# A change to a kernel

A Trainium2 kernel in raw Bass for eight cores. Each change is traced through the code before it is run; then its result is given, and at the end why.

## The inputs

From the reference program:

~~~python
kernel_name = 'mk_seq_postln_d1_jaxref_2048_64ac91'
~~~

The reference program's inputs, by name, type and shape, before any split over the cores:

~~~text
L0_attn_x: float32 [1, 8192, 2048]
L0_attn_Wq: float32 [2048, 2048]
L0_attn_Wk: float32 [2048, 2048]
L0_attn_Wv: float32 [2048, 2048]
L0_attn_Wo: float32 [2048, 2048]
L0_attn_dog_params: float32 [32, 7]
L0_attn_sinks: float32 [32]
L0_ffn_weight: float32 [2048, 2048]
L0_ffn_lora_A: float32 [8, 16, 2048]
L0_ffn_lora_B: float32 [8, 2048, 16]
L0_ffn_router_w: float32 [8, 2048]
~~~

## The kernel

This version passes the check below. Parts that the changes do not touch are left out, as marked.

~~~python
import numpy as np
import contextlib
import concourse.bass as bass
import concourse.mybir as mybir
from concourse.bass_utils import run_bass_kernel_spmd
F32 = mybir.dt.float32
BF16 = mybir.dt.bfloat16
ALU = mybir.AluOpType
ACT = mybir.ActivationFunctionType
NCORES = 8
DM = 2048
TOWN = 1024
NPAIR = 16
NSTEP = 64
NI = 16
# ... lines 16 to 25 left out
def by_dma(u, hh):
    if hh == 0:
        return u % 2 == 1 and 8 <= u < 104
    return 4 <= u < 120
def by_array(m):
    return [(u, hh) for u in (2 * m, 2 * m + 1) for hh in range(2) if not by_dma(u, hh)]
def pv_steps():
    due, at = [], {}
    for m in range(NSTEP + 1):
        if due and m >= due[0][0]:
            at[m] = due.pop(0)[1:]
        if m < NSTEP:
            pr, n, j = split(m)
# ... lines 39 to 51 stand in the diff
            units.append(("v", pr // 2, 6))
        if pr < 15:
# ... lines 54 to 75 stand in the diff
NWO = len(WOUT)
for _g in range(8):
# ... lines 78 to 84 stand in the diff
COPY_V = {x: n + 1 for n, x in enumerate(x for x in ARRAY_TR if not (x[0] >= 120 and x[0] % 2))}
COPY_S = {x: n + 1 for n, x in enumerate(x for x in ARRAY_TR if x[0] >= 120 and x[0] % 2)}
FFN_ORDER = [(t, 0) for t in range(4)] + [(0, 1), (1, 1)]
FFN_ORDER += [(t, oc) for oc in range(1, 4) for t in range(4)][2:]
FFN_ORDER += [(4, 0), (4, 1)]
FFN_ORDER += [(t, oc) for t in range(4, 8) for oc in range(4)
              if (t, oc) not in ((4, 0), (4, 1), (7, 3))]
FFN_ORDER += [(7, 3), (7, 4)]
FFN_NO = {x: n + 1 for n, x in enumerate(FFN_ORDER)}
def build_program(nc):
    x_in = nc.dram_tensor("xt", [3 * 128, NI * 512], F32, kind="ExternalInput")
    xr_in = nc.dram_tensor("xr", [TOWN, DM], F32, kind="ExternalInput")
    wq_in = nc.dram_tensor("wq", [NPAIR * 128, NI * 128], F32, kind="ExternalInput")
    wk_in = nc.dram_tensor("wk", [NPAIR * 128, NI * 128], F32, kind="ExternalInput")
    wv_in = nc.dram_tensor("wv", [8 * 128, NI * 256], F32, kind="ExternalInput")
    wo_in = nc.dram_tensor("wo", [4 * 128, NI * 512], F32, kind="ExternalInput")
    wt_in = nc.dram_tensor("wt", [4 * 128, NI * 512], F32, kind="ExternalInput")
    ar_in = nc.dram_tensor("ar", [128, NI * 136], F32, kind="ExternalInput")
# ... lines 103 to 109 left out
    sb = nc.alloc_sbuf_tensor("sb", [128, NB], BF16)
# ... lines 111 to 113 left out
    def take(n):
        off = top[0]
        top[0] += (n + 15) // 16 * 16
        assert top[0] <= NB, top[0]
        return off
    XT = [take(8192) for _ in range(3)]
    AT = take(16384)
    WO0 = take(8192)
    LATE0 = top[0]
    WK, WQ = [0, 0], [0, 0]
    WK[0], WQ[0] = take(2048), take(2048)
    WK[1], WQ[1] = take(2048), take(2048)
    WV = [take(4096) for _ in range(2)]
    LATE1 = top[0]
    KT = [take(1536) for _ in range(2)]
    QT = [take(1024) for _ in range(2)]
    VS = [take(3072) for _ in range(2)]
    PB = [[take(642) for _ in range(PBN[0])], [take(642) for _ in range(PBN[1])]]
    PT = [[take(2560) for _ in range(2)] for _ in range(2)]
    BI = [[take(2 * 640) for _ in range(2)] for _ in range(2)]
    TB = [[take(2 * 640) for _ in range(2)] for _ in range(2)]
    SX = [take(2 * 642) for _ in range(2)]
# ... lines 136 to 138 left out
    NSK = take(2 * 32)
    STA = [take(2 * 8) for _ in range(4)]
    LNS = [take(2 * 40) for _ in range(8)]
    DGP = SX[1]
    SETUP = PT[0][0]
    WO = [WO0] + XT
    R1 = [WV[0], WK[0], WV[1], WK[1]] + [LATE1 + 4096 * t for t in range(4)]
    WT = [LATE1 + 16384, WO0, XT[0], XT[1]]
# ... lines 147 to 152 left out
    assert LATE0 + 16384 <= LATE1 and RTS[1] + 128 <= LATE2
    def b(off, *dims, row=0, rows=128):
        return bass.AP(sb, row * NB + off, [[NB, rows]] + [list(d) for d in dims])
    def f(off, *dims, row=0, rows=128):
        return bass.AP(sf, row * NF + off // 2, [[NF, rows]] + [list(d) for d in dims])
    ctx = contextlib.ExitStack()
    psP = ctx.enter_context(nc.psum_tensor("psP", [128, 512], F32))
    psV = ctx.enter_context(nc.psum_tensor("psT", [128, 512], F32))
    psT = psV.bitcast(BF16)
    psS = [ctx.enter_context(nc.psum_tensor(f"psS{i}", [128, 1536], F32)) for i in range(2)]
    def p(t, off, *dims, row=0, rows=128):
        pitch = 1024 if t is psT else 1536 if t is psS[0] or t is psS[1] else 512
        return bass.AP(t, row * pitch + off, [[pitch, rows]] + [list(d) for d in dims])
    banks = [(psP, 0)] + [(psS[i // 3], 512 * (i % 3)) for i in range(6)]
    def bank(k, *dims, off=0):
        return p(banks[k][0], banks[k][1] + off, *dims)
# ... lines 169 to 175 stand in the diff
    d_bias = [[sem(f"d_bias{i}{h}") for h in range(2)] for i in range(2)]
    d_tr = [[[sem(f"d_tr{n}{h}{c}") for c in range(4)] for h in range(2)] for n in range(2)]
    d_wo = [[sem(f"d_wo{i}{q}") for q in range(4)] for i in range(4)]
    d_wt = [sem(f"d_wt{i}") for i in range(4)]
    d_ar, d_bt = sem("d_ar"), sem("d_bt")
    d_r = [sem(f"d_r{t}") for t in range(8)]
    d_yt = [sem(f"d_yt{t}") for t in range(8)]
    d_out = sem("d_out")
    s_proj, s_sc, s_tr, s_pv = sem("s_proj"), sem("s_sc"), sem("s_tr"), sem("s_pv")
    s_wo, s_rt, s_xt, s_ffn = sem("s_wo"), sem("s_rt"), sem("s_xt"), sem("s_ffn")
    s_par, s_flag, s_bm, s_rec, s_norm = (sem("s_par"), sem("s_flag"), sem("s_bm"),
                                          sem("s_rec"), sem("s_norm"))
    s_unv, s_add, s_stat, s_aggr, s_n1 = (sem("s_unv"), sem("s_add"), sem("s_stat"),
                                          sem("s_aggr"), sem("s_n1"))
    s_gate, s_scx, s_shift, s_n2v, s_huge = (sem("s_gate"), sem("s_scx"), sem("s_shift"),
                                             sem("s_n2v"), sem("s_huge"))
    s_parx, s_tab, s_sink, s_exp, s_ev = (sem("s_parx"), sem("s_tab"), sem("s_sink"),
                                          sem("s_exp"), sem("s_ev"))
    s_at, s_uns, s_log, s_rs, s_yb = (sem("s_at"), sem("s_uns"), sem("s_log"), sem("s_rs"),
                                      sem("s_yb"))
# ... lines 196 to 208 stand in the diff
        return d_wv[g % 2][q], 32 * (g // 2) + (16 if g % 2 == 0 else 32)
    def wo_at(oc, i):
        return d_wo[oc][i // 4], 64
    TR_DMA = {}
    for u in range(2 * NSTEP):
        for hh in range(2):
            if by_dma(u, hh):
                n, c = u // 4 % 2, u % 4
                TR_DMA[u, hh] = sum(1 for v in range(u % 8, u + 1, 8) if by_dma(v, hh)) * 16
    def tr_done(u, hh):
        if by_dma(u, hh):
            return d_tr[u // 4 % 2][hh][u % 4], TR_DMA[u, hh]
# ... lines 221 to 241 left out
    def tbank_before(m, done):
        for v, hh in reversed(by_array(m)[:done]):
            return (s_uns, COPY_S[v, hh]) if (v, hh) in COPY_S else (s_unv, COPY_V[v, hh])
        for k in range(m - 1, -1, -1):
            if k in PV_AT:
                return s_at, half(*PV_AT[k])
            for v, hh in reversed(by_array(k)):
                return (s_uns, COPY_S[v, hh]) if (v, hh) in COPY_S else (s_unv, COPY_V[v, hh])
        return None
    DST, TA, TU, GG = [SETUP + 2 * GW * k for k in range(4)]
    def col(k, n=1, step=1):
        return f(DGP + 2 * k, [step, n], rows=32)
    def row(off, c0=0, n=GW):
        return f(off + 2 * c0, [1, n], rows=32)
    z, mu = col(1, 2, 3), col(2, 2, 3)
    az, ez, dz, eq, lz, sp, ac, nb_, na1, ncc = (
        col(12, 2), col(14, 2), col(16, 2), col(18, 2), col(20, 2), col(22, 2), col(24, 2),
        col(26, 2), col(28), col(29))
# ... lines 260 to 267 stand in the diff
    STAT_NO = {x[1:3]: n + 1 for n, x in enumerate(WHOLE)}
    NSTAT = len(WHOLE)
    def tensor(t):
        held = {}
        free = dict.fromkeys(range(7))
        def need(at):
            if at is not None and held.get(at[0], 0) < at[1]:
                held[at[0]] = at[1]
                t.wait_ge(at[0], at[1])
        def project(unit, k):
            kind, a, c = unit[:3]
            if kind == "k":
# ... lines 280 to 286 stand in the diff
                                   b(XT[c] + i * 512, [1, 512]), start=(i == 0),
                                   stop=(i == NI - 1))
                    if i == NI - 1:
                        ins.then_inc(s_proj, 1)
                    yield 512
            elif kind == "q":
# ... lines 293 to 299 stand in the diff
                                   b(XT[c + 1] + i * 512, [1, 512]), start=(i == 0),
                                   stop=(i == NI - 1))
                    if i == NI - 1:
                        ins.then_inc(s_proj, 1)
                    yield 512
            elif kind == "v":
                for side in range(2):
                    blk, part = (c + side) // 4, (c + side) % 4
# ... lines 308 to 314 stand in the diff
                                       b(XT[blk] + i * 512 + part * 128, [1, 128]),
                                       b(WV[a % 2] + i * 256, [1, 256]), start=(i == 0),
                                       stop=(i == NI - 1))
                        if side == 1 and i == NI - 1:
                            ins.then_inc(s_proj, 1)
                        yield 256
            elif kind == "v1":
# ... lines 322 to 329 stand in the diff
                        ins.then_inc(s_proj, 1)
                    yield 256
            else:
                tt, oc, i0, i1 = unit[1:]
                for i in range(i0, i1):
                    if i % 4 == 0 or i == i0:
                        need(wo_at(oc, i))
                        need((s_at, half(min(i + 3, i1 - 1), tt // 4)))
                    if i == i0:
                        need(free[k])
                    ins = t.matmul(bank(k, [1, 512]), b(AT + i * 1024 + tt * 128, [1, 128]),
                                   b(WO[oc] + i * 512, [1, 512]), start=(i == i0),
                                   stop=(i == i1 - 1))
                    if i == i1 - 1:
                        ins.then_inc(s_wo, 1)
                    yield 512
                free[k] = (s_add, WOUT[unit])
                return
            free[k] = (s_ev, PROJ[unit])
        def run(live, cols=None):
            while live is not None and (cols is None or cols > 0):
                done = next(live, None)
                if done is None:
                    return
                if cols is not None:
                    cols -= done
        def in_turn(*lives):
# ... lines 357 to 366 stand in the diff
            need((s_ev, PROJ["k", pr, n + 1]))
            need((s_ev, PROJ["q", pr, n]))
            for which, base, c0, w in ((0, T0, 0, 384), (0, T0, 384, 256),
                                       (1, T1, 0, 256), (1, T1, 256, 384)):
                tile = n * 4 + 2 * j + which
                for hh in range(2):
                    need(free[1 + 3 * hh + (base + c0) // 512])
                    ins = t.matmul(
                        p(psS[hh], base + c0, [1, w]),
                        b(QT[pr % 2] + tile * 128, [1, 128], row=64 * hh, rows=64),
                        b(KT[pr % 2] + tile * 128 + c0, [1, w], row=64 * hh, rows=64),
                        start=True, stop=True, tile_position=(64 * hh, 0))
                    if which == 1:
                        ins.then_inc(s_sc, 1)
            for hh in range(2):
                free[1 + 3 * hh] = (s_bm, 4 * m + hh + 1)
                free[2 + 3 * hh] = free[3 + 3 * hh] = (s_bm, 4 * m + hh + 3)
        def transpose(m, turn):
            u, hh = by_array(m)[turn]
            t.wait_ge(s_norm, 2 * u + hh + 1)
            need(tbank_before(m, turn))
            for k in range(5):
                ins = t.transpose(p(psT, k * 128, [1, 128]),
                                  b(pslot(u, hh) + k * 128, [1, 128]), b(IDB, [1, 128]))
            ins.then_inc(s_tr, 1)
        def pv(pr, n, bank_free):
            g, u = pr // 2, pr * 8 + n * 4
            for c in range(4):
                for hh in range(2):
                    need(pt_done(u + c, hh))
            need(bank_free)
            for kb in (3, 4, 2, 5, 1, 6, 0, 7):
                c0, c1 = max(0, kb - 4), min(3, kb)
                need((s_ev, PROJ["v", g, n * 4 + kb]))
                for hh in range(2):
                    ins = t.matmul(
                        p(psV, c0 * 128, [1, (c1 - c0 + 1) * 128], row=64 * hh, rows=64),
                        b(VS[g % 2] + (n * 4 + kb) * 256 + ((2 * pr + hh) % 4) * 64, [1, 64]),
# ... lines 405 to 423 stand in the diff
            run(live)
# ... lines 425 to 431 stand in the diff
        spare = [2, 4, 5, 6, 1, 3, 0]
        for x in LATE[1:3]:
            k = spare.pop(0)
            run(project(x, k))
            spare.append(k)
        pv(15, 1, tbank_before(64, 0))
        for x in LATE[3:]:
            k = spare.pop(0)
            run(project(x, k))
            spare.append(k)
        for oc in range(4):
            for tt in range(4, 8):
                k = spare.pop(0)
                run(project(("wo", tt, oc, 0, 16), k))
                spare.append(k)
        def router(tt):
            k = spare.pop(0)
            need((d_ar, 16))
            need((d_yt[tt], 16))
            need(free[k])
            for i in range(NI):
                ins = t.matmul(bank(k, [1, 136]), b(AT + i * 1024 + tt * 128, [1, 128]),
                               b(ART + i * 136, [1, 136]), start=(i == 0), stop=(i == NI - 1))
            ins.then_inc(s_rt, 1)
            free[k] = (s_scx, tt + 1)
            spare.append(k)
        def low_transpose(tt):
            need((s_scx, tt + 1))
            need((s_se, tt) if tt else (s_at, 32))
            t.transpose(p(psT, 0, [1, 128]), b(SCX[tt % 4], [1, 128]),
                        b(IDB, [1, 128])).then_inc(s_xt, 1)
        def ffn(tt, oc, c0=0, w=512):
            k = spare.pop(0)
            need((d_wt[oc], 256))
            need((d_yt[tt], 16))
            need(free[k])
            for i in range(NI):
                t.matmul(bank(k, [1, w]), b(AT + i * 1024 + tt * 128, [1, 128]),
                         b(WT[oc] + i * 512 + c0, [1, w]), start=(i == 0), stop=False)
            return k
        def ffn_low(tt, oc, k, c0=0, w=512, slot=None):
            need((s_se, tt + 1))
            need((d_bt, 16))
            t.matmul(bank(k, [1, w]), b(SCT[tt], [1, 128]), b(BTT + oc * 512 + c0, [1, w]),
                     start=False, stop=True).then_inc(s_ffn, 1)
            free[k] = (s_add, rest_add_no(tt, oc if slot is None else slot))
            spare.append(k)
        for tt in range(4):
# ... lines 480 to 491 left out
        for x, k in zip(((2, 0), (3, 0), (0, 1), (1, 1)), on[2:]):
            ffn_low(*x, k)
        rest = [(tt, oc) for oc in range(1, 4) for tt in range(4)][2:]
        for idx, (tt, oc) in enumerate(rest):
            ffn_low(tt, oc, ffn(tt, oc))
            if idx in (1, 3, 5, 7):
                router(4 + idx // 2)
            if idx >= 8:
                low_transpose(idx - 4)
        for oc in range(2):
            k = ffn(4, oc)
            low_transpose(6 + oc)
            ffn_low(4, oc, k)
        for tt in range(4, 8):
            for oc in range(4):
                if (tt, oc) not in ((4, 0), (4, 1), (7, 3)):
                    ffn_low(tt, oc, ffn(tt, oc))
        ends = [ffn(7, 3, 0, 256), ffn(7, 3, 256, 256)]
# ... lines 510 to 517 stand in the diff
        v.tensor_tensor(az, az, z, ALU.min).then_inc(s_par, 1)
        v.wait_ge(s_parx, 1)
        v.tensor_scalar_add(dz, ez, 1.0).then_inc(s_par, 1)
        v.wait_ge(s_parx, 2)
        v.tensor_scalar_add(dz, dz, -1.0).then_inc(s_par, 1)
        v.wait_ge(s_par, 4)
        v.tensor_single_scalar(eq, dz, 0.0, ALU.is_equal).then_inc(s_par, 1)
        v.wait_ge(s_par, 5)
        v.tensor_tensor(dz, dz, eq, ALU.add).then_inc(s_par, 1)
        v.wait_ge(s_par, 6)
        v.tensor_tensor(lz, lz, eq, ALU.add).then_inc(s_par, 1)
        v.wait_ge(s_par, 7)
        v.reciprocal(dz, dz).then_inc(s_par, 1)
        v.wait_ge(s_par, 8)
        v.tensor_tensor(lz, lz, dz, ALU.mult).then_inc(s_par, 1)
        v.wait_ge(s_par, 9)
        v.tensor_tensor(lz, lz, ez, ALU.mult).then_inc(s_par, 1)
        v.wait_ge(s_par, 10)
        v.scalar_tensor_tensor(out=sp, in0=z, scalar=0.0, in1=lz, op0=ALU.max,
                               op1=ALU.add).then_inc(s_par, 1)
        v.wait_ge(s_par, 11)
        v.tensor_scalar_mul(sp, sp, SQ2).then_inc(s_par, 1)
        v.wait_ge(s_par, 12)
        v.reciprocal(ac, sp).then_inc(s_par, 1)
# ... lines 542 to 547 stand in the diff
        v.wait_ge(d_cid, 16)
        v.tensor_scalar(flg, f(CID, [1, 1]), 0.0, BIG, ALU.is_equal, ALU.mult).then_inc(s_flag, 1)
        v.wait_ge(s_parx, 4)
        v.wait_ge(s_par, 16)
        v.tensor_scalar(row(GG), row(TA), na1, ncc, ALU.mult, ALU.add).then_inc(s_par, 1)
        v.wait_ge(s_par, 17)
        v.wait_ge(s_parx, 6)
        v.scalar_tensor_tensor(out=row(GG), in0=row(TU), scalar=col(3), in1=row(GG),
                               op0=ALU.mult, op1=ALU.add).then_inc(s_par, 1)
        v.wait_ge(s_par, 18)
        v.memset(row(GG, 0, 128), BIG).then_inc(s_par, 1)
        v.wait_ge(s_par, 19)
        v.memset(row(GG, 640, GW - 640), BIG).then_inc(s_par, 1)
        def bias_min(u, hh):
# ... lines 562 to 571 left out
            v.tensor_tensor_reduce(
                out=f(SX[hh], [1, 640]), in0=p(psS[hh], T1 if c % 2 else T0, [1, 640]),
                in1=f(table, [1, 640]), scale=1.0, scalar=f(NSK + 2 * (2 * pr + hh), [1, 1]),
# ... lines 575 to 591 left out
        def wo_add(x, k):
            tt, oc, i0, i1 = x[1:]
            rc = R1[tt] + oc * 1024
            v.wait_ge(s_wo, WOUT[x])
            v.wait_ge(d_r[tt], 16)
            if i0:
                v.wait_ge(s_add, WOUT["wo", tt, oc, 0, i0])
            v.tensor_tensor(f(rc, [1, 512]), bank(k, [1, 512]), f(rc, [1, 512]),
                            ALU.add).then_inc(s_add, 1)
            if i1 == NI:
                v.wait_ge(s_add, WOUT[x])
                v.bn_stats(f(LNS[tt] + 12 * oc, [1, 6]), f(rc, [1, 512])).then_inc(s_stat, 1)
        for m in range(NSTEP):
            u = 2 * m
            turns = by_array(m)
            for w in (u, u + 1):
                for hh in range(2):
                    bias_min(w, hh)
            normalise(u)
            if len(turns) == 1:
                normalise(u + 1)
            for w, hh in turns:
                if w == u + 1 and hh == 0:
# ... lines 615 to 623 stand in the diff
            v.wait_ge(s_stat, no)
            v.bn_aggr(f(ls + 60, [1, 2]), f(ls, [1, 6 * slots])).then_inc(s_aggr, 1)
        def norm1(tt):
            ls, no = LNS[tt], N1_NO[tt]
            aggregate(tt, STAT_NO[tt, 3], 4)
            v.wait_ge(s_rs, no)
            v.tensor_scalar(f(R1[tt], [1, DM]), f(R1[tt], [1, DM]), f(ls + 60, [1, 1]),
                            f(ls + 64, [1, 1]), ALU.subtract, ALU.mult).then_inc(s_n1, 1)
        def huge():
            for k in range(2):
                v.memset(f(RTS[k] + 32, [1, 8]), HUGE).then_inc(s_huge, 1)
        spare = [2, 4, 5, 6, 1, 3, 0]
        wo_add(LATE[0], 0)
        rest = LATE[1:] + [("wo", tt, oc, 0, 16) for oc in range(4) for tt in range(4, 8)]
        for n, x in enumerate(rest):
            k = spare.pop(0)
            wo_add(x, k)
            spare.append(k)
            if n == 1:
                v.wait_ge(s_at, 32)
                huge()
            if x[2] == 3:
                norm1(x[1])
        def gate(tt):
            k = spare.pop(0)
            rs, g0 = RTS[tt % 2], 9 * tt
            lg, mx, rep, mr, ex, wd = (f(rs + 16 * j, [1, 8]) for j in range(6))
            nm, dn = f(rs + 96, [1, 1]), f(rs + 98, [1, 1])
            v.wait_ge(s_rt, tt + 1)
            if tt >= 2:
                v.wait_ge(s_scx, tt - 1)
            v.tensor_copy(lg, bank(k, [1, 8])).then_inc(s_gate, 1)
            v.wait_ge(s_gate, g0 + 1)
            v.max(out=mx, in_=lg).then_inc(s_gate, 1)
            v.wait_ge(s_gate, g0 + 2)
            if tt < 2:
                v.wait_ge(s_huge, tt + 1)
            v.tensor_copy(f(rs + 32, [1, 2]), f(rs + 16, [1, 2])).then_inc(s_gate, 1)
# ... lines 662 to 678 left out
            v.tensor_tensor(b(SCX[tt % 4], [16, 8], [1, 16]), bank(k, [16, 8], [1, 16], off=8),
                            f(rs + 80, [1, 8], [0, 16]), ALU.mult).then_inc(s_scx, 1)
            spare.append(k)
        def ffn_add(tt, oc, k, c0=0, w=512, slot=None):
            slot = oc if slot is None else slot
            rc = R1[tt] + oc * 1024 + 2 * c0
            no = FFN_NO[tt, slot]
            v.wait_ge(s_ffn, no)
            v.wait_ge(s_n1, N1_NO[tt])
            v.tensor_tensor(f(rc, [1, w]), bank(k, [1, w]), f(rc, [1, w]),
                            ALU.add).then_inc(s_add, 1)
            v.wait_ge(s_add, NWO + no)
            v.bn_stats(f(LNS[tt] + 12 * slot, [1, 6]), f(rc, [1, w])).then_inc(s_stat, 1)
        def norm2(tt):
            ls = LNS[tt]
            aggregate(tt, NSTAT + FFN_NO[tt, 4 if tt == 7 else 3], 5 if tt == 7 else 4)
# ... lines 695 to 702 left out
        for tt in range(4):
            gate(tt)
        on = [spare.pop(0) for _ in range(4)]
        ffn_add(0, 0, on[0])
        spare.append(on[0])
        on.append(spare.pop(0))
        ffn_add(1, 0, on[1])
        spare.append(on[1])
        on.append(spare.pop(0))
        for x, k in zip(((2, 0), (3, 0), (0, 1), (1, 1)), on[2:]):
# ... lines 713 to 715 left out
        for idx, (tt, oc) in enumerate(rest):
            k = spare.pop(0)
# ... lines 718 to 723 left out
        for tt in range(4, 8):
            for oc in range(4):
                if (tt, oc) != (7, 3):
                    k = spare.pop(0)
# ... lines 728 to 731 left out
        ends = [spare.pop(0), spare.pop(0)]
# ... lines 733 to 735 left out
    def scalar(s):
# ... lines 737 to 748 left out
        def evacuate(unit, k):
            kind, a, c = unit[:3]
            s.wait_ge(s_proj, PROJ[unit])
            if kind == "k":
                if a >= 2 and c == 0:
                    s.wait_ge(s_sc, 16 * (a - 1))
                s.activation(b(KT[a % 2] + c * 512, [1, 512]), bank(k, [1, 512]),
                             ACT.Copy).then_inc(s_ev, 1)
            elif kind == "q":
                if a >= 2 and c == 0:
                    s.wait_ge(s_sc, 16 * (a - 1))
                s.activation(b(QT[a % 2] + c * 512 + 127, [128, 4], [-1, 128]),
                             bank(k, [128, 4], [1, 128]), ACT.Copy,
                             scale=-SCALE).then_inc(s_ev, 1)
            elif kind == "v":
                if a >= 2 and c == 0:
                    s.wait_ge(s_pv, half(2 * a - 3, 1))
                s.activation(b(VS[a % 2] + c * 256, [1, 512]), bank(k, [1, 512]),
                             ACT.Copy).then_inc(s_ev, 1)
            else:
                s.activation(b(VS[0] + c * 256, [1, 256]), bank(k, [1, 256]),
                             ACT.Copy).then_inc(s_ev, 1)
# ... lines 771 to 776 left out
        def new_tables(pr, c):
            if pr:
                s.wait_ge(s_bm, 2 * (8 * pr - 6 + c) + 2)
            if c == 0:
                s.wait_ge(s_flag, 3)
# ... lines 782 to 789 left out
        def exponent(u, hh):
            pr, n, c = u // 8, u // 4 % 2, u % 4
            st = STA[u % 4]
            if n == 0 and c == 0:
                if u:
                    s.wait_ge(s_exp, 2 * u + hh - 1)
                s.activation(f(SX[hh] + 2 * 640, [1, 1]), f(NSK + 2 * (2 * pr + hh), [1, 1]),
# ... lines 797 to 800 left out
            if slot_before[u, hh] is not None:
                at, no = tr_done(slot_before[u, hh], hh)
                s.wait_ge(at, no)
            s.activation(b(pslot(u, hh), [1, 641]), f(SX[hh], [1, 641]), ACT.Exp,
                         bias=f(st + 4 * hh + 2, [1, 1]), scale=-1.0,
                         accum_out=f(st + 8 + 2 * hh, [1, 1])).then_inc(s_exp, 1)
        def unload(u, hh):
            pr, n, c = u // 8, u // 4 % 2, u % 4
            s.wait_ge(s_tr, TR_NO[u, hh])
            s.wait_ge(s_pv, half(pr - 1, n))
            s.activation(b(PT[n][hh] + c * 640, [1, 640]), p(psT, 0, [1, 640]),
                         ACT.Copy).then_inc(s_uns, 1)
        def keep_a(pr, n):
            s.wait_ge(s_pv, half(pr, n))
            s.activation(b(AT + pr * 1024 + n * 512, [1, 512]), p(psV, 0, [1, 512]),
# ... lines 816 to 832 stand in the diff
            if n == 1 and pr + 1 < NPAIR:
                new_tables(pr + 1, j)
            turns = by_array(m)
# ... lines 836 to 843 stand in the diff
        def scales(tt, no):
            ls = LNS[tt]
            s.wait_ge(s_aggr, no)
            if no == 1:
                s.wait_ge(s_flag, 2)
            s.activation(f(ls + 66, [1, 1]), f(ls + 62, [1, 1]), ACT.Ln,
                         bias=f(CID + 12, [1, 1])).then_inc(s_log, 1)
            s.wait_ge(s_log, no)
            s.activation(f(ls + 64, [1, 1]), f(ls + 66, [1, 1]), ACT.Exp,
                         scale=-0.5).then_inc(s_rs, 1)
        def y_cast(tt):
            s.wait_ge(s_n1, N1_NO[tt])
# ... lines 856 to 858 left out
        for tt in range(4):
            scales(tt, tt + 1)
        for tt in range(4):
            y_cast(tt)
        for tt in range(4, 8):
# ... lines 864 to 881 left out
        for tt in range(4):
            gate_exp(tt)
        for tt in range(4):
            low_unload(tt)
        rest = [(tt, oc) for oc in range(1, 4) for tt in range(4)][2:]
        for idx, (tt, oc) in enumerate(rest):
            if oc == 3:
                norm2(tt)
            if idx in (1, 3, 5, 7):
                gate_exp(4 + idx // 2)
            if idx >= 8:
                low_unload(idx - 4)
        low_unload(6)
        low_unload(7)
        for tt in range(4, 8):
            norm2(tt)
    def gpsimd(g):
        def load(dst, src, row0, cols, c0, width, done):
            g.dma_start(out=b(dst, [1, width]),
# ... lines 901 to 914 stand in the diff
        def load_wv(grp):
            if grp >= 2:
                g.wait_ge(s_proj, PROJ["v", grp - 2, 10])
            for q in range(8):
                load(WV[grp % 2] + 512 * q, wv_in, grp * 128, NI * 256, 512 * q, 512,
                     d_wv[grp % 2][q // 2])
        def load_wv0(q):
            load(WV[0] + 1024 * q, wv_in, 0, NI * 256, 1024 * q, 1024, d_wv[0][q])
        def load_wo(oc):
            for q in range(16):
                load(WO[oc] + 512 * q, wo_in, oc * 128, NI * 512, 512 * q, 512,
                     d_wo[oc][q // 4])
        def load_wt(oc):
            for q in range(16):
                load(WT[oc] + 512 * q, wt_in, oc * 128, NI * 512, 512 * q, 512, d_wt[oc])
        def load_r(tt):
# ... lines 931 to 938 stand in the diff
        g.wait_ge(s_fill, 1)
        g.affine_select(b(IDB, [1, 128]), b(IDB, [1, 128]), [[-1, 128]], ALU.is_equal, zero,
# ... lines 941 to 956 stand in the diff
            if n == 1 and j == 0:
                if pr + 2 < NPAIR:
                    load_wk(pr + 2)
                    load_wq(pr + 2)
                if pr == 14:
                    g.wait_ge(s_proj, max(PROJ["k", 14, 2], PROJ["q", 14, 1]))
                    load_r(1)
            if n == 0 and j == 1 and pr % 2 == 1:
                if pr // 2 + 2 < 8:
                    load_wv(pr // 2 + 2)
                if pr == 13:
                    g.wait_ge(s_proj, PROJ["v", 6, 10])
                    load_r(0)
                    for u in (99, 101, 103):
                        at, no = tr_done(u, 0)
                        g.wait_ge(at, no)
                    load_wo(0)
        for u in (118, 119):
            at, no = tr_done(u, 1)
            g.wait_ge(at, no)
        g.wait_ge(s_proj, max(PROJ["k", 15, 0], PROJ["v", 7, 10]))
        load_r(2)
        load_wo(1)
        g.wait_ge(s_proj, max(PROJ["k", 15, 2], PROJ["q", 15, 1]))
        load_r(3)
        load_wo(2)
        load_wo(3)
        g.wait_ge(s_at, 32)
        load_wt(0)
        load(ART, ar_in, 0, NI * 136, 0, NI * 136, d_ar)
        load(BTT, bt_in, 0, DM, 0, DM, d_bt)
        for oc in range(3):
            g.wait_ge(s_wo, WOUT["wo", 7, oc, 0, 16])
# ... lines 990 to 995 stand in the diff
        y.dma_start(out=bass.AP(g_dram, 0, [[GW, 32], [1, GW]]), in_=row(GG)).then_inc(d_g, 16)
        def load_bias(pr):
            if pr >= 2:
                y.wait_ge(s_bm, 2 * (8 * pr - 9) + 2)
            for hh in range(2):
                y.dma_start(out=f(BI[pr % 2][hh], [1, 640]),
                            in_=bass.AP(g_dram, (2 * pr + hh) * GW, [[1, 128], [1, 640]])
                            ).then_inc(d_bias[pr % 2][hh], 16)
        def transpose(u, hh):
            pr, n, c = u // 8, u // 4 % 2, u % 4
            y.wait_ge(s_norm, 2 * u + hh + 1)
            if pr and c == 0:
                y.wait_ge(s_pv, half(pr - 1, n))
            y.dma_start_transpose(out=b(PT[n][hh] + c * 640, [128, 5], [1, 128]),
# ... lines 1010 to 1020 stand in the diff
                    if by_dma(u, hh):
                        transpose(u, hh)
            if n == 1 and j == 1 and pr + 2 < NPAIR:
                load_bias(pr + 2)
        y.wait_ge(s_at, 32)
        for tt in range(4, 8):
            y.dma_start(out=f(R1[tt], [1, DM]),
                        in_=bass.AP(xr_in, tt * 128 * DM, [[DM, 128], [1, DM]])
                        ).then_inc(d_r[tt], 16)
        def store(tt, c0, c1):
            y.dma_start(out=bass.AP(y_out, tt * 128 * DM + c0, [[DM, 128], [1, c1 - c0]]),
                        in_=f(R1[tt] + 2 * c0, [1, c1 - c0])).then_inc(d_out, 16)
        for tt in range(8):
# ... lines 1034 to 1036 left out
        for tt in range(7):
# ... lines 1038 to 1056 left out
def kernel(L0_attn_x, L0_attn_Wq, L0_attn_Wk, L0_attn_Wv, L0_attn_Wo,
# ... lines 1058 to 1061 left out
    def cols(w, width):
        w = np.asarray(w, dtype=f32)
        n = w.shape[1] // width
        return np.ascontiguousarray(
            w.reshape(NI, 128, n, width).transpose(2, 1, 0, 3).reshape(n * 128, NI * width))
# ... lines 1067 to 1069 left out
    wo = cols(L0_attn_Wo, 512)
# ... lines 1071 to 1086 left out
    for c in range(NCORES):
# ... lines 1088 to 1090 left out
        xt = xs.reshape(3, 512, NI, 128).transpose(0, 3, 2, 1).reshape(3 * 128, NI * 512)
        in_maps.append({
            "xt": np.ascontiguousarray(xt), "xr": flip(own),
            "wq": wq, "wk": wk, "wv": wv, "wo": wo, "wt": wt, "ar": ar, "bt": bt,
            "dog": dog, "snk": snk, "cid": np.full((128, 4), float(c), f32),
        })
    res = run_bass_kernel_spmd(nc, in_maps, core_ids=list(range(NCORES)))
    y = np.concatenate([flip(r["y"]) for r in res.results], axis=0)
    return y.reshape(1, 8192, DM)
~~~

## The check

Each version is built for the chip and then run in the instruction-level simulator with its race detector on. The run must end, and the outputs must be finite and agree with the reference within bounds. A version can fail by a data race, a semaphore race, a deadlock, NaN or inf, wrong values, a read of memory that it has not written, or a refusal by the build. The simulator fills memory that was never written with NaN and refuses most reads of bytes that still belong to an earlier tile.

## Change 1, to the kernel above

~~~diff
--- before.py
+++ after.py
@@ -39,13 +39,14 @@
             if j == 1:
                 due.append((m + (2 if by_dma(2 * m, 1) else 1), pr, n))
     return at
+OPEN_BANK = (6, 0, 1, 2, 3, 4)
 PV_AT = pv_steps()
 PV_STEP = {half: m for m, half in PV_AT.items()}
 def dense_plan():
     opening = [("k", 0, 0), ("k", 1, 0)] + [("v1", 0, t) for t in range(4)]
-    opening += [("q", 0, 0), ("k", 0, 1), ("k", 1, 1)]
-    units = [("v", 0, 4), ("v", 0, 6), ("k", 0, 2), ("q", 0, 1), ("q", 1, 0),
-             ("v", 0, 8), ("v", 0, 10)]
+    opening += [("k", 0, 1), ("k", 1, 1)] + [("v1", 0, t) for t in range(4, 8)]
+    opening += [("q", 0, 0)]
+    units = [("q", 1, 0), ("k", 0, 2), ("v", 0, 8), ("v", 0, 10)]
     for pr in range(1, NPAIR):
         units += [("k", pr, 2), ("q", pr, 1)]
         if pr % 2 == 0:
@@ -54,22 +55,22 @@
             units += [("k", pr + 1, 0), ("k", pr + 1, 1), ("q", pr + 1, 0)]
             tiles = (8, 10) if pr % 2 == 0 else (0, 2, 4)
             units += [("v", pr // 2 + pr % 2, t) for t in tiles]
-    begun = [(0, 0), (1, 0), (2, 0), (3, 0), (0, 1)]
-    units += [("wo", t, oc, 0, 15) for t, oc in begun]
-    late = [("wo", t, oc, 0, 16) for t, oc in ((1, 1), (2, 1), (3, 1), (0, 2), (1, 2))]
-    late += [("wo", t, oc, 15, 16) for t, oc in begun]
-    late += [("wo", t, oc, 0, 16) for t, oc in ((2, 2), (3, 2), (0, 3), (1, 3), (2, 3), (3, 3))]
+    begun = [(t, oc) for oc in range(2) for t in range(4)][:126 - len(units)]
+    full = [(t, oc) for oc in range(4) for t in range(4) if (t, oc) not in begun]
+    upto = {x: 14 if k < 2 else 15 for k, x in enumerate(begun)}
+    units += [("wo", t, oc, 0, upto[t, oc]) for t, oc in begun]
+    late = [("wo", t, oc, 0, 16) for t, oc in full[:5]]
+    late += [("wo", t, oc, upto[t, oc], 16) for t, oc in begun]
+    late += [("wo", t, oc, 0, 16) for t, oc in full[5:]]
+    units += late
     first, second = {}, {}
     for m in range(NSTEP):
-        if m == 63:
-            units += late
-        first[m] = units.pop(0) if units else None
-        second[m] = units.pop(0) if units else None
+        first[m], second[m] = units.pop(0), units.pop(0)
     return opening, first, second, units
 OPENING, FIRST, SECOND, LATE = dense_plan()
 ORDER = list(OPENING)
 for _m in range(NSTEP):
-    ORDER += [x for x in (FIRST[_m], SECOND[_m]) if x]
+    ORDER += [FIRST[_m], SECOND[_m]] + ([("q", 0, 1)] if _m == 0 else [])
 ORDER += LATE + [("wo", t, oc, 0, 16) for oc in range(4) for t in range(4, 8)]
 PROJ = {x: n + 1 for n, x in enumerate(x for x in ORDER if x[0] != "wo")}
 WOUT = {x: n + 1 for n, x in enumerate(x for x in ORDER if x[0] == "wo")}
@@ -78,7 +79,7 @@
     for _t in range(0, 12, 2):
         if ("v", _g, _t) in PROJ:
             PROJ["v", _g, _t + 1] = PROJ["v", _g, _t]
-for _t in range(4):
+for _t in range(8):
     PROJ["v", 0, _t] = PROJ["v1", 0, _t]
 ARRAY_TR = [x for m in range(NSTEP) for x in by_array(m)]
 TR_NO = {x: n + 1 for n, x in enumerate(ARRAY_TR)}
@@ -169,7 +170,7 @@
     def sem(name):
         return ctx.enter_context(nc.semaphore(name))
     d_dog, d_cid, d_snk, d_g = sem("d_dog"), sem("d_cid"), sem("d_snk"), sem("d_g")
-    d_x = [[sem(f"d_x{i}{q}") for q in range(4)] for i in range(3)]
+    d_x = [[sem(f"d_x{i}{q}") for q in range(8)] for i in range(3)]
     d_wk = [[sem(f"d_wk{i}{q}") for q in range(4)] for i in range(2)]
     d_wq = [[sem(f"d_wq{i}{q}") for q in range(4)] for i in range(2)]
     d_wv = [[sem(f"d_wv{i}{q}") for q in range(4)] for i in range(2)]
@@ -196,13 +197,9 @@
     s_gex, s_se, s_n2s = sem("s_gex"), sem("s_se"), sem("s_n2s")
     s_fill = sem("s_fill")
     def wk_at(pr, q):
-        if pr < 2:
-            return d_wk[pr][0], 16
-        return d_wk[pr % 2][q], 16 * (pr // 2 + (q == 0))
+        return d_wk[pr % 2][q], 16 * (pr // 2 + 1)
     def wq_at(pr, q):
-        if pr < 2:
-            return d_wq[pr][0], 16
-        return d_wq[pr % 2][q], 16 * (pr // 2 + (q == 0))
+        return d_wq[pr % 2][q], 16 * (pr // 2 + 1)
     def wv_at(g, q):
         if g == 0:
             return d_wv[0][q], 16
@@ -260,8 +257,7 @@
     flg = f(CID + 8, [1, 1])
     def rest_add_no(t, oc):
         return NWO + FFN_NO[t, oc]
-    WO_LAST = {t: max(WOUT["wo", t, oc, i0, i1] for oc in range(4) for i0, i1 in
-                      ((0, 16), (15, 16)) if ("wo", t, oc, i0, i1) in WOUT) for t in range(8)}
+    WO_LAST = {t: max(no for x, no in WOUT.items() if x[1] == t) for t in range(8)}
     N1_ORDER = sorted(range(8), key=lambda t: WO_LAST[t])
     N1_NO = {t: n + 1 for n, t in enumerate(N1_ORDER)}
     WHOLE = [x for x in ORDER if x[0] == "wo" and x[4] == 16]
@@ -280,7 +276,8 @@
                 for i in range(NI):
                     if i % 4 == 0:
                         need(wk_at(a, i // 4))
-                        need((d_x[c][i // 4], 16))
+                    if i % 2 == 0:
+                        need((d_x[c][i // 2], 16))
                     if i == 0:
                         need(free[k])
                     ins = t.matmul(bank(k, [1, 512]), b(WK[a % 2] + i * 128, [1, 128]),
@@ -293,7 +290,8 @@
                 for i in range(NI):
                     if i % 4 == 0:
                         need(wq_at(a, i // 4))
-                        need((d_x[c + 1][i // 4], 16))
+                    if i % 2 == 0:
+                        need((d_x[c + 1][i // 2], 16))
                     if i == 0:
                         need(free[k])
                     ins = t.matmul(bank(k, [1, 512]), b(WQ[a % 2] + i * 128, [1, 128]),
@@ -308,7 +306,8 @@
                     for i in range(NI):
                         if i % 4 == 0:
                             need(wv_at(a, i // 4))
-                            need((d_x[blk][i // 4], 16))
+                        if i % 2 == 0:
+                            need((d_x[blk][i // 2], 16))
                         if i == 0:
                             need(free[k])
                         ins = t.matmul(bank(k, [1, 256], off=256 * side),
@@ -322,8 +321,12 @@
                 for i in range(NI):
                     if i % 4 == 0:
                         need(wv_at(0, i // 4))
-                        need((d_x[0][i // 4], 16))
-                    ins = t.matmul(bank(k, [1, 256]), b(XT[0] + i * 512 + c * 128, [1, 128]),
+                    if i % 2 == 0:
+                        need((d_x[c // 4][i // 2], 16))
+                    if i == 0:
+                        need(free[k])
+                    ins = t.matmul(bank(k, [1, 256]),
+                                   b(XT[c // 4] + i * 512 + c % 4 * 128, [1, 128]),
                                    b(WV[0] + i * 256, [1, 256]), start=(i == 0),
                                    stop=(i == NI - 1))
                     if i == NI - 1:
@@ -357,10 +360,12 @@
             lives = list(lives)
             while lives:
                 for live in list(lives):
-                    for _ in range(4):
-                        if next(live, None) is None:
+                    for _ in range(2):
+                        done = next(live, None)
+                        if done is None:
                             lives.remove(live)
                             break
+                        yield done
         def scores(m):
             pr, n, j = split(m)
             need((s_ev, PROJ["k", pr, n]))
@@ -405,19 +410,22 @@
                         b(PT[n][hh] + c0 * 640 + (kb - c0) * 128, [512, c1 - c0 + 1], [1, 128]),
                         start=(kb == 3), stop=(kb == 7), tile_position=(0, 64 * hh))
             ins.then_inc(s_pv, 1)
-        in_turn(project(OPENING[0], 0), project(OPENING[1], 1),
-                *(project(OPENING[2 + k], 2 + k) for k in range(4)))
-        in_turn(project(OPENING[6], 5), project(OPENING[7], 6), project(OPENING[8], 0))
+        run(in_turn(*(project(OPENING[k], k) for k in range(6))))
+        run(in_turn(*(project(OPENING[6 + k], OPEN_BANK[k]) for k in range(6))))
+        run(project(OPENING[12], 5))
         t.wait_ge(s_fill, 2)
         live = project(FIRST[0], 0)
         for m in range(NSTEP):
             scores(m)
             run(live)
-            live = project(SECOND[m], 1 if m in PV_AT else 3) if SECOND[m] else None
+            live = project(SECOND[m], 1 if m in PV_AT or m == 0 else 3)
+            size = 8192
+            if m == 0:
+                live, size = in_turn(live, project(("q", 0, 1), 3)), 16384
             turns = by_array(m)
             share = {1: (0.5,), 2: (0.36, 0.33), 4: (0.25, 0.2, 0.25, 0.2)}[len(turns)]
             for turn in range(len(turns)):
-                run(live, 8192 * share[turn])
+                run(live, size * share[turn])
                 if turn == len(turns) - 1 and m not in PV_AT:
                     run(live)
                 transpose(m, turn)
@@ -425,7 +433,7 @@
             if m in PV_AT:
                 pv(*PV_AT[m], tbank_before(m, len(turns)))
             after = FIRST[m + 1] if m + 1 < NSTEP else LATE[0]
-            live = project(after, 0) if after else None
+            live = project(after, 0)
             if m not in PV_AT:
                 run(live, 1536)
         run(live)
@@ -510,8 +518,6 @@
         ffn_low(7, 3, ends[0], 0, 256, 3)
         ffn_low(7, 3, ends[1], 256, 256, 4)
     def vector(v):
-        v.wait_ge(d_snk, 16)
-        v.tensor_scalar_mul(f(NSK, [1, 32]), f(NSK, [1, 32]), -1.0).then_inc(s_flag, 1)
         v.wait_ge(d_dog, 16)
         v.tensor_scalar_mul(az, z, -1.0).then_inc(s_par, 1)
         v.wait_ge(s_par, 1)
@@ -542,6 +548,8 @@
         v.wait_ge(s_par, 13)
         v.scalar_tensor_tensor(out=nb_, in0=mu, scalar=-1.0, in1=ac, op0=ALU.mult,
                                op1=ALU.mult).then_inc(s_par, 1)
+        v.wait_ge(d_snk, 16)
+        v.tensor_scalar_mul(f(NSK, [1, 32]), f(NSK, [1, 32]), -1.0).then_inc(s_flag, 1)
         v.memset(f(CID + 12, [1, 1]), EPS).then_inc(s_flag, 1)
         v.tensor_scalar_mul(na1, col(0), -1.0).then_inc(s_par, 1)
         v.tensor_scalar_mul(ncc, col(6), -1.0).then_inc(s_par, 1)
@@ -615,9 +623,9 @@
                     normalise(w)
                 if (w, hh) in COPY_V:
                     unload(w, hh)
-            if FIRST[m] and FIRST[m][0] == "wo":
+            if FIRST[m][0] == "wo":
                 wo_add(FIRST[m], 0)
-            if SECOND[m] and SECOND[m][0] == "wo":
+            if SECOND[m][0] == "wo":
                 wo_add(SECOND[m], 1 if m in PV_AT else 3)
         def aggregate(tt, no, slots):
             ls = LNS[tt]
@@ -816,17 +824,18 @@
                          ACT.Copy).then_inc(s_at, 1)
         for k in range(6):
             evacuate(OPENING[k], k)
+        for k in range(6):
+            evacuate(OPENING[6 + k], OPEN_BANK[k])
+        evacuate(OPENING[12], 5)
         new_tables(0, 0)
         new_tables(0, 1)
-        for x, k in zip(OPENING[6:], (5, 6, 0)):
-            evacuate(x, k)
         for m in range(NSTEP):
             pr, n, j = split(m)
             u = 2 * m
             for w in (u, u + 1):
                 for hh in range(2):
                     exponent(w, hh)
-            if FIRST[m] and FIRST[m][0] != "wo":
+            if FIRST[m][0] != "wo":
                 evacuate(FIRST[m], 0)
             if n == 0 and j == 0:
                 next_tables(pr)
@@ -836,8 +845,10 @@
             for turn, (w, hh) in enumerate(turns):
                 if (w, hh) in COPY_S:
                     unload(w, hh)
-            if SECOND[m] and SECOND[m][0] != "wo":
-                evacuate(SECOND[m], 1 if m in PV_AT else 3)
+            if SECOND[m][0] != "wo":
+                evacuate(SECOND[m], 1 if m in PV_AT or m == 0 else 3)
+            if m == 0:
+                evacuate(("q", 0, 1), 3)
             if m in PV_AT:
                 keep_a(*PV_AT[m])
         keep_a(15, 1)
@@ -901,14 +912,17 @@
                         in_=bass.AP(src, row0 * cols + c0, [[cols, 128], [1, width]])
                         ).then_inc(done, 16)
         def load_x(blk, q):
-            load(XT[blk] + q * 2048, x_in, blk * 128, NI * 512, q * 2048, 2048, d_x[blk][q])
+            load(XT[blk] + q * 1024, x_in, blk * 128, NI * 512, q * 1024, 1024, d_x[blk][q])
+        def load_wk_piece(pr, q):
+            load(WK[pr % 2] + 512 * q, wk_in, pr * 128, NI * 128, 512 * q, 512, d_wk[pr % 2][q])
         def load_wk(pr):
-            g.wait_ge(s_proj, PROJ["k", pr - 2, 2])
+            if pr >= 2:
+                g.wait_ge(s_proj, PROJ["k", pr - 2, 2])
             for q in range(4):
-                load(WK[pr % 2] + 512 * q, wk_in, pr * 128, NI * 128, 512 * q, 512,
-                     d_wk[pr % 2][q])
+                load_wk_piece(pr, q)
         def load_wq(pr):
-            g.wait_ge(s_proj, PROJ["q", pr - 2, 1])
+            if pr >= 2:
+                g.wait_ge(s_proj, PROJ["q", pr - 2, 1])
             for q in range(4):
                 load(WQ[pr % 2] + 512 * q, wq_in, pr * 128, NI * 128, 512 * q, 512,
                      d_wq[pr % 2][q])
@@ -931,8 +945,11 @@
             g.dma_start(out=f(R1[tt], [1, DM]),
                         in_=bass.AP(xr_in, tt * 128 * DM, [[DM, 128], [1, DM]])
                         ).then_inc(d_r[tt], 16)
-        load(WK[0], wk_in, 0, NI * 128, 0, 2048, d_wk[0][0])
+        load_wk_piece(0, 0)
         load_x(0, 0)
+        load_wk_piece(1, 0)
+        load_wv0(0)
+        load_x(0, 1)
         zero = g.alloc_register("fillzero")
         g.reg_mov(zero, 0.0)
         g.memset(b(IDB, [1, 128]), 1.0).then_inc(s_fill, 1)
@@ -941,16 +958,18 @@
                         base=0, channel_multiplier=1).then_inc(s_fill, 1)
         g.iota(f(DST, [1, GW], rows=32), [[-1, GW]], base=639, channel_multiplier=0,
                allow_small_or_imprecise_dtypes=True).then_inc(s_fill, 1)
-        load(WK[1], wk_in, 128, NI * 128, 0, 2048, d_wk[1][0])
-        load_wv0(0)
         for q in range(1, 4):
-            load_x(0, q)
+            load_wk_piece(0, q)
+            load_wk_piece(1, q)
+            load_x(0, 2 * q)
             load_wv0(q)
-        load(WQ[0], wq_in, 0, NI * 128, 0, 2048, d_wq[0][0])
-        for blk in (1, 2):
-            for q in range(4):
-                load_x(blk, q)
-        load(WQ[1], wq_in, 128, NI * 128, 0, 2048, d_wq[1][0])
+            load_x(0, 2 * q + 1)
+        for q in range(8):
+            load_x(1, q)
+        load_wq(0)
+        load_wq(1)
+        for q in range(8):
+            load_x(2, q)
         load_wv(1)
         for m in range(NSTEP):
             pr, n, j = split(m)
@@ -990,6 +1009,7 @@
             load_wt(oc + 1)
     def sync(y):
         y.dma_start(out=f(DGP, [1, 8], rows=32), in_=dog_in.ap()).then_inc(d_dog, 16)
+        y.wait_ge(d_x[0][1], 16)
         y.dma_start(out=f(CID, [1, 4]), in_=cid_in.ap()).then_inc(d_cid, 16)
         y.dma_start(out=f(NSK, [1, 32]), in_=snk_in.ap()).then_inc(d_snk, 16)
         y.wait_ge(s_par, 20)
@@ -1010,11 +1030,12 @@
                                   in_=b(pslot(u, hh), [1, 640])
                                   ).then_inc(d_tr[n][hh][c], 16)
         y.wait_ge(d_g, 16)
+        y.wait_ge(d_x[1][7], 16)
         load_bias(0)
         for m in range(NSTEP):
             pr, n, j = split(m)
             if m == 0:
-                y.wait_ge(d_x[2][3], 16)
+                y.wait_ge(d_x[2][7], 16)
                 load_bias(1)
             for u in (2 * m, 2 * m + 1):
                 for hh in range(2):
~~~

### Trace

1. The diff, in order.
 - `OPEN_BANK` is added. The opening now has k 0/1, twelve further projections and eight `v1` tiles, and `units` starts with q10, k02, v8, v10.
 - `begun`, `full`, `upto` and `late` are rebuilt. `FIRST`/`SECOND` always pop, and q01 is inserted at m=0.
 - The `PROJ` alias loop runs to 8.
 - `d_x` grows to 8 semaphores per block, and the `wk_at`/`wq_at` values change.
 - `WO_LAST` is generalised.
 - Projection waits go to two-chunk steps, and `v1` gains a `free[k]` wait and reads `XT[c // 4]`.
 - `in_turn` becomes a generator. The opening is issued in 6, 6 and 1, and the second slot of step 0 carries two projections.
 - The vector NSK scaling moves later, and `if FIRST[m]` guards go.
 - Scalar evacuation is reordered to match.
 - gpsimd loads are split into pieces, and sync gains waits on `d_x`.

2. Load semaphores. `load_x` moves 1024 columns, which is two chunks of 512, on `d_x[blk][q]`, and readers use `i // 2`: i=0 gives q 0, i=8 gives q 4, i=15 falls under q 7. `wk_at(0,q)` is 16 after one piece, and `wk_at(2,q)` is 32 after the second. `wq_at` is alike. `wv_at(2,q)` is 48: 16 from `load_wv0` plus two pieces of 16. Each count matches its increments. The twelve extra semaphores bring the visible total to about 148, below the 256 on the core that the Trainium skill's overview gives, of which some are reserved.

3. Opening banks. Units 0-5 use banks 0-5. Units 6-11 use 6,0,1,2,3,4, and unit 12 uses 5. Does a second use overwrite an unread bank? `need(free[k])` waits on `s_ev` of the earlier unit, now in `v1` too. ScalarE evacuates in the same sequence, and `ORDER` numbers it so. In `in_turn`, lives finish in list order, so the `s_proj` counts agree. This closes.

4. Step 0. `SECOND[0]` is k02 in bank 1 and q01 is in bank 3. `free[1]` is (s_bm,1) and `free[3]` is (s_bm,3) after `scores(0)`. The interleave gives k02 first, so it increments first, and `ORDER` lists k02 then q01. The scalar side evacuates bank 1 then 3. `scores(2)` needs k02 and q01, both finished in step 0. All `v1` tiles 0-7 precede the pv at m=2, and v8/v10 come at m=1, before pv(0,1) at m=5. No cycle appears.

5. Vector start and sync. Could moving NSK alter `s_flag`? The order remains NSK, EPS memset, `flg`, so values 1, 2, 3 keep their meanings. `d_snk` now follows `d_x[0][1]`, a load gpsimd issues with no wait on sync. `d_x[1][7]` is likewise issued without one. This closes.

6. Unit counts. Before `begun`: 4 at the start, 30 from k2/q1 over fifteen pairs, 7 from v 6, 42 from the next pair's k,k,q, and 35 from v tiles, in all 118. So `[:126 - 118]` takes eight: (0..3,0) and (0..3,1). `full` is (0,2),(1,2),(2,2),(3,2),(0,3),(1,3),(2,3),(3,3). `late` is 5 + 8 + 3 = 16. Of 142 units, 128 are popped, leaving 14 in `LATE`, as many as before, so the `spare` rotation keeps its phase.

7. AT readiness. The pair-14 half-0 pv comes at m=59. `SECOND[59]` is (1,0) with `upto` 14, reading i up to 13, hence needing pair 13 only. `FIRST[60]` is (2,0), up to 15, after that pv. `FIRST[63]` is (0,2) with all 16, after pv(15,0) at m=62. `wo_add` with i0=14 looks up `("wo", 0, 0, 0, 14)`, which exists. No hang here.

8. The LATE sequence on VectorE. `FIRST[63]` and `SECOND[63]` take (0,2) and (1,2). `LATE` is then (2,2),(3,2),(0,3), then the eight closing parts (0,0,14,16),(1,0,14,16),(2,0,15,16),(3,0,15,16),(0,1,15,16)..., then (1,3),(2,3),(3,3). The vector loop runs `wo_add(LATE[0], 0)`, then n=0 is (3,2), and n=1 is (0,3). The unchanged test is `if x[2] == 3: norm1(x[1])`. Is every quarter of token tile 0 complete when n=1 meets it?

9. `wo_add` issues `bn_stats` only under `if i1 == NI`. For (0,0) the first part ended at 14 and for (0,1) at 15, so neither has produced statistics. Their closing parts are n=2 and n=6 of `rest`, later in the same vector stream. The old `full[:5]` equivalent was (1,1),(2,1),(3,1),(0,2),(1,2), with no oc 3, so there `norm1` came after the closing parts. Now `full[4]` is (0,3).

10. Does a wait inside `norm1` hold it back? It calls `aggregate(0, STAT_NO[0, 3], 4)`. `WHOLE` begins (0,2),(1,2),(2,2),(3,2),(0,3), so `STAT_NO[0,3]` is 5, and `s_stat` does reach 5 after (0,3). The n==1 wait `s_at` 32 is met by pv(15,1), which PE issues after `LATE[1:3]`, so no deadlock blocks the way. `bn_aggr` then reads `f(ls, [1, 24])`: slots 0 and 1, floats 0-11 of `LNS[0]`, plus slots 2 and 3. The printed writers of those first twelve floats are the `bn_stats` of (0,0) and (0,1), both behind it. `LNS` has its own `take`, so no printed earlier store fills them.

11. Consequences behind that read. The unwritten bytes would enter the mean and variance, `scales(0, 1)` and the `tensor_scalar` on `R1[0]`. Then `wo_add` for (0,0) rewrites `R1[0]` with no wait on `s_n1` while `y_cast(0)` may read it after `s_n1` 1, a further race. Both come after the `bn_aggr`.

12. Forecast. The opening, banks and loads hold. The certain fault, on every schedule, is tile 0's `bn_aggr` reading two statistic slots never written; it comes ahead of the `R1[0]` race. The unwritten read should be reported first, with NaN as its other possible label.

Verdict before the run: it reads memory that it has not written, or goes out of bounds (chance of passing: 3 in 100).

### Result

The version read memory that it had not written, or went out of bounds.

~~~text
RuntimeError: Attempt to read data for sbuf tensor sb (id: 6) accessed memory that's partially uninitialized
~~~

## Why change 1 failed

Another version passed the same check. Against the failing version:

~~~diff
--- before.py
+++ after.py
@@ -259,6 +259,7 @@
         return NWO + FFN_NO[t, oc]
     WO_LAST = {t: max(no for x, no in WOUT.items() if x[1] == t) for t in range(8)}
     N1_ORDER = sorted(range(8), key=lambda t: WO_LAST[t])
+    assert N1_ORDER == list(range(8))
     N1_NO = {t: n + 1 for n, t in enumerate(N1_ORDER)}
     WHOLE = [x for x in ORDER if x[0] == "wo" and x[4] == 16]
     STAT_NO = {x[1:3]: n + 1 for n, x in enumerate(WHOLE)}
@@ -633,7 +634,7 @@
             v.bn_aggr(f(ls + 60, [1, 2]), f(ls, [1, 6 * slots])).then_inc(s_aggr, 1)
         def norm1(tt):
             ls, no = LNS[tt], N1_NO[tt]
-            aggregate(tt, STAT_NO[tt, 3], 4)
+            aggregate(tt, max(STAT_NO[tt, oc] for oc in range(4)), 4)
             v.wait_ge(s_rs, no)
             v.tensor_scalar(f(R1[tt], [1, DM]), f(R1[tt], [1, DM]), f(ls + 60, [1, 1]),
                             f(ls + 64, [1, 1]), ALU.subtract, ALU.mult).then_inc(s_n1, 1)
@@ -650,7 +651,7 @@
             if n == 1:
                 v.wait_ge(s_at, 32)
                 huge()
-            if x[2] == 3:
+            if WOUT[x] == WO_LAST[x[1]]:
                 norm1(x[1])
         def gate(tt):
             k = spare.pop(0)
~~~

The rule comes from the code: `norm1` may run only after all four quarters of a token tile have their `bn_stats`, which `wo_add` issues only under `if i1 == NI`. The changed `late` puts `full[:5]` ahead of the closing parts, and `full[4]` is now (0,3). VectorE therefore meets (0,3) at n=1, while (0,0) and (0,1) close at n=2 and n=6. The unchanged `if x[2] == 3:` fires `norm1(0)`. Its wait is `STAT_NO[0, 3]` = 5, which (0,2),(1,2),(2,2),(3,2),(0,3) satisfy, so `bn_aggr` reads 24 floats of `LNS[0]` with only slots 2 and 3 written. That matches "partially uninitialized"; the message names only tensor `sb`, but the code and the passing version, which changes only the place and wait of `norm1` and adds an assertion, fix the instruction.

In the earlier kernel the five whole units at the head of `late` held no quarter 3, so the closing parts preceded every (t,3).

The repair cures it: `WOUT[x] == WO_LAST[x[1]]` moves `norm1(0)` to (0,1,15,16), and the `max` over `STAT_NO` makes it wait for 10. Both are needed: after the move, a wait for 5 would not cover the `bn_stats` of (0,1), number 10, and the Trainium skill says that the DRAIN after each VectorE op does not make a same-engine read after write safe.

A chip would give wrong values (not run): the statistics take leftover bytes, and later adds land on an already normalised `R1[0]`.

The trace in hindsight. The forecast was right, by the right cause; steps 8 to 10 decided it. Step 1 is false: "k 0/1, twelve further projections and eight `v1` tiles"; `OPENING` holds 13 units, four k, eight `v1` and one q. Step 11 is false: "`y_cast(0)` may read it" during the (0,0) add, "a further race", repeated in step 12. ScalarE runs `scales(0..3)` before any `y_cast`, and `scales(3, 4)` waits for `s_aggr` 4, from `norm1(3)`, after all tile 0 adds. The real second harm is that VectorE adds into normalised data, with no wait on `s_n1` before the add; the passing version lacks it, since `norm1(0)` follows tile 0's last add. The passing run settles the doubts on opening, banks and loads in the simulator.

To carry over. When a change reorders work units, check each later trigger that takes one unit, such as quarter 3, to be the last of its group, and the semaphore count it waits for.
